# A change to a kernel

A Trainium2 kernel in Tile for eight cores. Each change is traced through the code before it is run; then its result is given, and at the end why.

## The inputs

From the reference program:

~~~python
kernel_name = 'mk_conv_seq_d2_conv_nchw512_3912d8'
~~~

The reference program's inputs, by name, type and shape, before any split over the cores:

~~~text
x: bfloat16 [8, 512, 32, 32]
L0_conv_Wq: bfloat16 [512, 512]
L0_conv_bq: bfloat16 [512]
L0_conv_Wk: bfloat16 [512, 512]
L0_conv_bk: bfloat16 [512]
L0_conv_Wv: bfloat16 [512, 512]
L0_conv_bv: bfloat16 [512]
L0_conv_Wo: bfloat16 [512, 512]
L0_conv_bo: bfloat16 [512]
L0_conv_Wsp: bfloat16 [8, 512]
L0_conv_bsp: bfloat16 [8]
L0_conv_Wse1: bfloat16 [32, 512]
L0_conv_bse1: bfloat16 [32]
L0_conv_Wse2: bfloat16 [512, 32]
L0_conv_bse2: bfloat16 [512]
L0_conv_gamma: bfloat16 [512]
L0_conv_beta: bfloat16 [512]
L1_conv_PE: bfloat16 [32, 32, 32]
L1_conv_Wq: bfloat16 [256, 512]
L1_conv_bq: bfloat16 [256]
L1_conv_Wk: bfloat16 [256, 512]
L1_conv_bk: bfloat16 [256]
L1_conv_Wv: bfloat16 [512, 512]
L1_conv_bv: bfloat16 [512]
L1_conv_W1: bfloat16 [512, 512]
L1_conv_b1: bfloat16 [512]
L1_conv_W2: bfloat16 [512, 512]
L1_conv_b2: bfloat16 [512]
~~~

## The kernel

This version passes the check below.

~~~python
import math
from contextlib import ExitStack
import ml_dtypes
import numpy as np
from concourse import bass, mybir
from concourse.libnrt import PhysicalAddress, get_dma_mask_from_physical, logical_to_physical_core_id
BF = mybir.dt.bfloat16
F32 = mybir.dt.float32
AF = mybir.ActivationFunctionType
OP = mybir.AluOpType
AX = mybir.AxisListType
NT = 8
CT = 4
H = 8
def input_shard_spec():
    return {"x": (("core_a", "core_b", "hbm"), None, None, None)}
def _pool_tables():
    n = np.arange(1024)
    r, c = n // 32, n % 32
    pm = np.zeros((1024, 49), np.float32)
    up = np.zeros((49, 1024), np.float32)
    for i in range(7):
        r0, r1 = math.floor(i * 32 / 7), math.ceil((i + 1) * 32 / 7)
        for j in range(7):
            c0, c1 = math.floor(j * 32 / 7), math.ceil((j + 1) * 32 / 7)
            pm[(r >= r0) & (r < r1) & (c >= c0) & (c < c1), i * 7 + j] = 1.0
    cell = (r * 7 // 32) * 7 + (c * 7 // 32)
    up[cell, n] = 1.0
    return pm, up
SCALE0 = 0.125
SCALE1 = 1.0 / math.sqrt(32.0)
def send_piece(tc, cc, sem, dst_ap, src_ap, first, stores):
    for arm in tc.SwitchCoreId([mybir.EngineType.Pool, mybir.EngineType.SP], n=256):
        rank = arm.logical % 8
        if rank == 0:
            if first:
                cc.wait_entry_barrier(synchronizes=dst_ap(None))
            inc = 0
            for r in range(1, 8):
                src = logical_to_physical_core_id(arm.logical + r, arm.node_id_4, trn_type="TRN2")
                inc += bin(get_dma_mask_from_physical(src, arm.pa.phys)).count("1")
            cc.wait_inc(sem, inc, acquire=dst_ap(None))
            stores()
        else:
            dst = logical_to_physical_core_id(arm.logical - rank, arm.node_id_4, trn_type="TRN2")
            pa = PhysicalAddress.from_phys(dst, node_id=arm.node_id_4)
            cc.remote_dma(dst_ap(rank), src_ap, remote_sem=sem, pid=pa.pnc, routing_id=pa.rid,
                          dma_engine_mask=get_dma_mask_from_physical(arm.pa.phys, dst))
def kernel(tc, ins, outs):
    nc = tc.nc
    out = outs[0]
    pm_np, up_np = _pool_tables()
    pm_d = nc.inline_tensor(np.ascontiguousarray(pm_np.reshape(8, 128, 49).transpose(1, 0, 2)), name="pm_tab")
    up_d = nc.inline_tensor(up_np.astype(ml_dtypes.bfloat16), name="up_tab")
    id_d = nc.inline_tensor(np.eye(128).astype(ml_dtypes.bfloat16), name="id_tab")
    hm_np = np.zeros((128, 2), np.float32)
    for i in range(2):
        hm_np[(np.arange(128) % 64) // 32 == i, i] = 1.0
    hmask_d = nc.inline_tensor(hm_np, name="hmask_tab")
    def mm(*a, **k):
        return tc.keep_in_program_order(nc.tensor.matmul(*a, **k))
    def pin(inst, on=True):
        return tc.keep_in_program_order(inst) if on else inst
    def trn(*a):
        return tc.keep_in_program_order(nc.tensor.transpose(*a))
    with ExitStack() as es:
        cp = es.enter_context(tc.sbuf_pool(name="const", bufs=1))
        ep = es.enter_context(tc.sbuf_pool(name="epool", bufs=14))
        sp = es.enter_context(tc.sbuf_pool(name="small", bufs=2))
        ps_av = es.enter_context(tc.psum_pool(name="ps_av", bufs=1))
        ps0 = ExitStack()
        ps_s = ps0.enter_context(tc.psum_pool(name="ps_s0", bufs=2))
        ps_pj = ps0.enter_context(tc.psum_pool(name="ps_pj", bufs=2))
        def slot(dt=F32):
            return ps_s.tile([128, 2, 512] if dt == F32 else [128, 4, 512], dt, tag="s", name="s")
        bsrc = ["pj"]
        flip = [0]
        def bank(dt=F32):
            shape = [128, 1, 512] if dt == F32 else [128, 2, 512]
            if bsrc[0] == "pj":
                return ps_pj.tile(shape, dt, tag="pj", name="pj")
            if bsrc[0] == "av":
                flip[0] ^= 1
                return ps_av.tile(shape, dt, tag=f"av{flip[0]}", name="pj")
            return slot(dt)
        def accs():
            return [ps_av.tile([128, 512], F32, tag=f"av{j}", name=f"av{j}") for j in range(2)]
        xs = cp.tile([128, CT, 1024], BF, name="xs", tag="tx")
        xin = ins["x"].rearrange("b (t p) h w -> p (b t) (h w)", p=128)
        for t in range(CT):
            (nc.sync if t % 2 == 0 else nc.scalar).dma_start(out=xs[:, t, :], in_=xin[:, t, :])
        wse1 = cp.tile([32, 512], BF, name="wse1")
        nc.sync.dma_start(out=wse1[:], in_=ins["L0_conv_Wse1"][:, :])
        ident = cp.tile([128, 128], BF, name="ident")
        nc.scalar.dma_start(out=ident[:], in_=id_d[:, :])
        wse2 = cp.tile([128, CT, 32], BF, name="wse2")
        nc.scalar.dma_start(out=wse2[:], in_=ins["L0_conv_Wse2"].rearrange("(t p) j -> p t j", p=128))
        wT = {}
        for nm in ["L0_conv_Wq", "L0_conv_Wk", "L0_conv_Wv", "L0_conv_Wo", "L1_conv_Wq", "L1_conv_Wk",
                   "L1_conv_Wv", "L1_conv_W1", "L1_conv_W2"]:
            ro = ins[nm].shape[0]
            w = cp.tile([128, CT, ro], BF, name="wT_" + nm, tag="tw_" + nm)
            nc.sync.dma_start_transpose(out=w[:, :, :], in_=ins[nm][:, :])
            wT[nm] = w
        col = {}
        vcols = {}
        def load_vecs(tag, vecs):
            n = sum(k for _, k in vecs)
            vrow = cp.tile([n, 128], BF, name="vrow" + tag)
            o = 0
            for name, k in vecs:
                if k == 2:
                    for c in range(2):
                        for d in range(2):
                            nc.gpsimd.dma_start(out=vrow[o:o + 2, d * 64 + c * 32:d * 64 + c * 32 + 32],
                                                in_=ins[name].rearrange("(k c d e) -> c d k e", k=2, c=2, d=2)[c, d])
                else:
                    nc.gpsimd.dma_start(out=vrow[o:o + k, :], in_=ins[name].rearrange("(k p) -> k p", p=128))
                col[name] = (tag, o)
                o += k
            return vrow
        def turn_vecs(tag, vrow):
            n = vrow.shape[0]
            p = bank(BF)
            trn(p[:, 0, 0:n], vrow[:, :], ident[0:n, 0:n])
            vcols[tag] = cp.tile([128, n], F32, name="vcol" + tag)
            nc.vector.tensor_copy(vcols[tag][:], p[:, 0, 0:n])
        def vc(name, t, k=1):
            tag, o = col[name]
            return vcols[tag][:, o + t:o + t + k]
        def vcd(name, t):
            tag, o = col[name]
            return vcols[tag][:, bass.ds(t + o, 1)]
        vrow_a = load_vecs("a", [("L0_conv_bse2", 4), ("L0_conv_bq", 4), ("L0_conv_bk", 4)])
        bse1 = cp.tile([32, 1], BF, name="bse1")
        nc.gpsimd.dma_start(out=bse1[:], in_=ins["L0_conv_bse1"].rearrange("(p f) -> p f", f=1))
        wsp = cp.tile([8, 512], BF, name="wsp")
        nc.gpsimd.dma_start(out=wsp[:], in_=ins["L0_conv_Wsp"][:, :])
        rows = cp.tile([1, 512 * 2 + 8], BF, name="rows")
        nc.gpsimd.dma_start(out=rows[:, 1024:1032], in_=ins["L0_conv_bsp"].rearrange("(o f) -> o f", o=1))
        pm = cp.tile([128, NT, 49], F32, name="pm", tag="toT")
        nc.gpsimd.dma_start(out=pm[:], in_=pm_d[:, :, :])
        up = cp.tile([49, 1024], BF, name="up")
        nc.gpsimd.dma_start(out=up[:], in_=up_d[:, :])
        vrow_b = load_vecs("b", [("L0_conv_bv", 4), ("L0_conv_gamma", 4), ("L0_conv_beta", 4), ("L1_conv_b1", 4),
                                 ("L1_conv_b2", 4), ("L1_conv_bq", 2), ("L1_conv_bk", 2)])
        for i, nm in enumerate(["L0_conv_bo", "L1_conv_bv"]):
            nc.gpsimd.dma_start(out=rows[:, 512 * i:512 * (i + 1)], in_=ins[nm].rearrange("(o f) -> o f", o=1))
        hmask = cp.tile([128, 2], F32, name="hmask")
        nc.gpsimd.dma_start(out=hmask[:], in_=hmask_d[:, :])
        k1 = cp.tile([128, 2, 1024], BF, name="k1")
        def load_pe():
            for t in range(2):
                for j in range(4):
                    nc.gpsimd.dma_start(out=k1[32 * j:32 * j + 32, t, :], in_=ins["L1_conv_PE"].rearrange("d h w -> d (h w)"))
        load_pe()
        ones = cp.tile([1, 128], BF, name="ones")
        nc.vector.memset(ones[:], 1.0)
        onesc = cp.tile([128, 1], F32, name="onesc")
        nc.vector.memset(onesc[:], 1.0)
        e8 = cp.tile([1, 128], BF, name="e8")
        nc.vector.memset(e8[:], 0.0)
        nc.vector.memset(e8[:, 8:9], 1.0)
        xpow = cp.tile([128, 1], F32, name="xpow")
        nc.vector.memset(xpow[:], -0.5)
        mrow = cp.tile([128, 1024], BF, name="mrow")
        mv = cp.tile([128, CT, 128], BF, name="mv")
        psum_x = cp.tile([128, CT], F32, name="psum_x")
        xf = cp.tile([128, CT, 1024], BF, name="xf", tag="txf")
        for t in range(CT):
            nc.vector.tensor_scalar(xf[:, t, :], xs[:, t, :], 1.0, 0.0, OP.mult, OP.add, accum_out=psum_x[:, t:t + 1])
        w_ps = slot(BF)
        for t in range(CT):
            trn(w_ps[:, 0, t * 32:(t + 1) * 32], wse1[:, t * 128:(t + 1) * 128], ident[0:32, 0:32])
        for t in range(CT):
            trn(w_ps[0:32, 2, t * 128:(t + 1) * 128], wse2[:, t, :], ident[:, :])
        wse1T = cp.tile([128, CT, 32], BF, name="wse1T")
        nc.scalar.copy(wse1T[:], w_ps[:, 0, 0:128].rearrange("p (t k) -> p t k", t=CT))
        wse2T = cp.tile([32, 512], BF, name="wse2T")
        nc.scalar.copy(wse2T[:], w_ps[0:32, 2, :])
        turn_vecs("a", vrow_a)
        w3_ps = slot(BF)
        for t in range(CT):
            trn(w3_ps[:, 0, t * 8:t * 8 + 8], wsp[:, t * 128:(t + 1) * 128], ident[0:8, 0:8])
        wspT = cp.tile([128, CT, 8], BF, name="wspT")
        nc.scalar.copy(wspT[:], w3_ps[:, 0, 0:32].rearrange("p (t k) -> p t k", t=CT))
        pooled = cp.tile([128, CT], BF, name="pooled")
        nc.vector.tensor_scalar(pooled[:], psum_x[:], 1.0 / 1024, None, OP.mult)
        h_ps = slot()
        for t in range(CT):
            mm(h_ps[0:32, 0, 0:1], wse1T[:, t, :], pooled[:, t:t + 1], start=t == 0, stop=t == CT - 1)
        h1 = cp.tile([32, 1], BF, name="h1")
        nc.vector.tensor_scalar(h1[:], h_ps[0:32, 0, 0:1], bse1[:], 0.0, OP.add, OP.max)
        for t in range(CT):
            mm(h_ps[:, 1, t:t + 1], wse2T[:, t * 128:(t + 1) * 128], h1[:], start=True, stop=True)
        cw = cp.tile([128, CT], F32, name="cw")
        nc.vector.tensor_tensor(cw[:], h_ps[:, 1, 0:CT], vc("L0_conv_bse2", 0, 4), OP.add)
        nc.scalar.activation(cw[:], cw[:], AF.Tanh, scale=0.5)
        nc.vector.tensor_scalar(cw[:], cw[:], 0.5, 0.5, OP.mult, OP.add)
        for t in (0, 3, 1, 2):
            if t == 3:
                nc.scalar.activation(xf[:, t, :], xs[:, t, :], AF.Copy, scale=cw[:, t:t + 1])
            else:
                nc.vector.tensor_scalar(xf[:, t, :], xs[:, t, :], cw[:, t:t + 1], None, OP.mult)
        sp_ps = slot()
        for n in range(NT):
            for t in range(CT):
                mm(sp_ps[:, 0, n * 8:n * 8 + 8], xs[:, t, n * 128:(n + 1) * 128], wspT[:, t, :],
                   start=(n == 0 and t == 0), stop=False, skip_group_check=True)
        for n in range(NT):
            mm(sp_ps[:, 0, n * 8:n * 8 + 8], ones[:, 0:128], rows[:, 1024:1032], start=False, stop=True, skip_group_check=True)
        th = cp.tile([128, 64], F32, name="th")
        nc.scalar.activation(th[:], sp_ps[:, 0, 0:64], AF.Tanh, scale=0.5)
        mgb = cp.tile([49, 8], BF, name="mgb")
        mtok = cp.tile([128, NT, H], F32, name="mtok")
        minv = cp.tile([128, NT, H], F32, name="minv")
        def mask_cells():
            p = bank()
            for n in range(NT):
                mm(p[0:49, 0, 0:8], pm[:, n, :], th[:, n * 8:n * 8 + 8], start=n == 0, stop=n == NT - 1)
            nc.vector.tensor_scalar(mgb[:], p[0:49, 0, 0:8], 0.0, None, OP.is_gt)
        def mask_tokens():
            p = bank()
            for n in range(NT):
                mm(p[:, 0, n * 8:n * 8 + 8], up[:, n * 128:(n + 1) * 128], mgb[:], start=True, stop=True)
            nc.vector.tensor_copy(mtok[:], p[:, 0, 0:64].rearrange("p (n h) -> p n h", n=NT))
            nc.vector.tensor_copy(v0[:, :, :, 64:65], mtok[:].unsqueeze(3))
            nc.vector.tensor_scalar(minv[:], mtok[:], -1.0, 1.0, OP.mult, OP.add)
        def mask_rows():
            nc.vector.memset(mrow[:], 1.0)
            for c in range(2):
                p = bank()
                mm(p[0:8, 0, :], mgb[:], up[:, c * 512:(c + 1) * 512], start=True, stop=True)
                nc.vector.tensor_scalar(mrow[0:8, c * 512:(c + 1) * 512], p[0:8, 0, :], -1.0, 1.0, OP.mult, OP.add)
        qk0 = cp.tile([128, 2, CT, 1024], BF, name="qk0", tag="tqk0")
        q0, k0 = qk0[:, 0], qk0[:, 1]
        v01 = cp.tile([128, NT * H * 65 + NT * 512], BF, name="v01", tag="tv01")
        v0 = v01[:, 0:NT * H * 65].rearrange("p (m h d) -> p m h d", m=NT, h=H)
        v1 = v01[:, NT * H * 65:].rearrange("p (m c) -> p m c", m=NT)
        est = cp.tile([128, 16, 2, 512], BF, name="est", tag="tbig")
        X1 = cp.tile([128, CT, 1024], BF, name="X1")
        qz = cp.tile([128, 2, 2, 1024], BF, name="qz")
        oT = cp.tile([128, CT, 1024], BF, name="oT", tag="toT")
        u9 = cp.tile([128, 512], BF, name="u9")
        bvb = cp.tile([128, 512], BF, name="bvb")
        wqk1 = {}
        dens = cp.tile([128, 128], F32, name="dens")
        denall = dens[:, 0:64].rearrange("p (a t j n) -> p a t j n", a=2, t=CT, j=2)
        tot0 = dens[:, 64:96].rearrange("p (h m j) -> p h m j", h=CT, m=4)
        sum1 = dens[:, 96:128].rearrange("p (h m j) -> p h m j", h=CT, m=4)
        sum0 = cp.tile([128, CT, 4, 2, 2], F32, name="sum0")
        def hsl(a):
            return slice(a * 512, (a + 1) * 512)
        def proj0(p, b, dst, w, bn, t, c, act=False):
            for ct in range(CT):
                mm(p[:, b, :], wT[w][:, ct, t * 128:(t + 1) * 128], xf[:, ct, hsl(c)], start=ct == 0, stop=ct == CT - 1)
            yield
            if act:
                nc.scalar.activation(dst[:, t, hsl(c)], p[:, b, :], AF.Identity, bias=vc(bn, t))
            else:
                nc.vector.tensor_scalar(dst[:, t, hsl(c)], p[:, b, :], vc(bn, t), None, OP.add)
        def q_0(p, b, t, c, act=False):
            return proj0(p, b, q0, "L0_conv_Wq", "L0_conv_bq", t, c, act)
        def k_0(p, b, t, c, act=False):
            return proj0(p, b, k0, "L0_conv_Wk", "L0_conv_bk", t, c, act)
        def v_0(p, b, m):
            for ct in range(CT):
                mm(p[:, b, :], xf[:, ct, m * 128:(m + 1) * 128], wT["L0_conv_Wv"][:, ct, :], start=ct == 0, stop=ct == CT - 1)
            yield
            mb = mtok[:, m, :].unsqueeze(2).to_broadcast([128, H, 64])
            nc.vector.tensor_tensor(v0[:, m, :, 0:64], p[:, b, :].rearrange("p (h d) -> p h d", h=H), mb, OP.mult)
            vdone.add(m)
        vdone = set()
        def mean_rows(p, b):
            xmean = cp.tile([128, CT], BF, name="xmean")
            nc.vector.tensor_tensor(xmean[:], pooled[:], cw[:], OP.mult)
            for t in range(CT):
                for ct in range(CT):
                    mm(p[:, b, t:t + 1], wT["L0_conv_Wv"][:, ct, t * 128:(t + 1) * 128], xmean[:, ct:ct + 1],
                       start=ct == 0, stop=ct == CT - 1)
            yield
            nc.vector.memset(mv[:], 0.0)
            for t in range(CT):
                for j in range(2):
                    nc.vector.tensor_copy(mv[64 * j:64 * j + 64, t, 2 * t + j:2 * t + j + 1], p[64 * j:64 * j + 64, b, t:t + 1])
                nc.vector.tensor_copy(mv[:, t, 8:9], vc("L0_conv_bv", t))
        def u_rows(p, b):
            for ct in range(CT):
                mm(p[:, b, :], mv[:, ct, :], wT["L0_conv_Wo"][:, ct, :], start=ct == 0, stop=False)
            mm(p[:, b, :], e8[:], rows[:, 0:512], start=False, stop=True)
            yield
            nc.vector.tensor_copy(u9[:], p[:, b, :])
        def bv_rows(p, b):
            mm(p[:, b, :], ones[:, 0:128], rows[:, 512:1024], start=True, stop=True)
            yield
            nc.vector.tensor_copy(bvb[:], p[:, b, :])
        def prep_l1():
            for nm in ("L1_conv_Wq", "L1_conv_Wk"):
                w = cp.tile([128, CT, 256], BF, name="wp_" + nm)
                src = wT[nm][:].rearrange("p t (k c d e) -> p t k c d e", k=2, c=2, d=2)
                dst = w[:].rearrange("p t (k d c e) -> p t k d c e", k=2, c=2, d=2)
                for t in range(CT):
                    for k in range(2):
                        for c in range(2):
                            nc.gpsimd.tensor_copy(dst[:, t, k, :, c, :], src[:, t, k, c, :, :])
                wqk1[nm] = w
            start_qk()
        def start_qk():
            for t in range(2):
                for i in range(2):
                    nc.vector.tensor_scalar(qz[:, t, i, :], k1[:, t, :], vc("L1_conv_bq", t), hmask[:, i:i + 1], OP.add, OP.mult)
                nc.vector.tensor_scalar(k1[:, t, :], k1[:, t, :], vc("L1_conv_bk", t), None, OP.add)
        at = {}
        atT = {}
        yn = {}
        def half_tiles(a):
            at[a] = cp.tile([128, 4, 512], BF, name=f"at{a}", tag="tat")
            atT[a] = cp.tile([128, CT, 512], BF, name=f"atT{a}", tag=f"tatT{a}")
            yn[a] = cp.tile([128, 4, 512], BF, name=f"yn{a}", tag="tyn")
        def s_0(u):
            a, t, m = u
            s = slot()
            ms = slice(m * 128, (m + 1) * 128)
            for j in range(2):
                mm(s[:, j, :], k0[64 * j:64 * j + 64, t, ms], q0[64 * j:64 * j + 64, t, hsl(a)], start=True, stop=True)
            e = ep.tile([128, 2, 512], BF, tag="e", name="e")
            nc.scalar.activation(e[:], s[:], AF.Exp, scale=SCALE0)
            return e
        def av_0(a, t, m, e, av):
            for n in range(4):
                for j in range(2):
                    mm(av[j][:, n * 65:n * 65 + 65], e[:, j, n * 128:(n + 1) * 128], v0[:, m, 2 * t + j, :],
                       start=(m == 0 and n == 0), stop=m == NT - 1, skip_group_check=True)
        def fin_0(a, t, av):
            den = denall[:, a, t]
            mi = minv[:, 4 * a:4 * a + 4, 2 * t:2 * t + 2].rearrange("p n h -> p h n")
            mk = mtok[:, 4 * a:4 * a + 4, 2 * t:2 * t + 2].rearrange("p n h -> p h n")
            avv = [av[j][:, 0:260].rearrange("p (n d) -> p n d", n=4) for j in range(2)]
            r = sp.tile([128, 2, 4], F32, tag="r", name="r")
            for j in range(2):
                nc.vector.tensor_tensor(den[:, j], avv[j][:, :, 64], mi[:, j], OP.add)
            nc.vector.reciprocal(r[:], den)
            nc.vector.tensor_tensor(r[:], r[:], mk, OP.mult)
            for j in range(2):
                h = 2 * t + j
                nc.vector.tensor_tensor(at[a][:, :, h * 64:(h + 1) * 64], avv[j][:, :, 0:64],
                                        r[:, j].unsqueeze(2).to_broadcast([128, 4, 64]), OP.mult)
        def tr_at(p, b, a, t):
            for n in range(4):
                trn(p[:, b, n * 128:(n + 1) * 128], at[a][:, n, t * 128:(t + 1) * 128], ident[:])
            yield
            pin(nc.vector.tensor_copy(atT[a][:, t, :], p[:, b, :]), a == 1)
        def wo_ln(p, b, a, n):
            ns = slice((4 * a + n) * 128, (4 * a + n + 1) * 128)
            y = p[:, b, :]
            mm(y, mrow[:, ns], u9[:], start=True, stop=False, skip_group_check=True)
            for ct in range(CT):
                mm(y[:, ct * 128:(ct + 1) * 128], xf[:, ct, ns], ident[:], start=False, stop=False, skip_group_check=True)
            for ct in range(CT):
                mm(y, atT[a][:, ct, n * 128:(n + 1) * 128], wT["L0_conv_Wo"][:, ct, :], start=False, stop=ct == CT - 1, skip_group_check=True)
            yield
            yield from norm(y, yn[a][:, n, :], a == 1)
        def norm(y, dst, on=False):
            st = sp.tile([128, 6], F32, tag="st", name="st")
            pin(nc.vector.bn_stats(st[:], y), on)
            mvv = sp.tile([128, 2], F32, tag="mvv", name="mvv")
            pin(nc.vector.bn_aggr(mvv[:], st[:]), on)
            rs = sp.tile([128, 1], F32, tag="rs", name="rs")
            pin(nc.vector.tensor_scalar(rs[:], mvv[:, 1:2], 1e-5, None, OP.add), on)
            nc.gpsimd.tensor_tensor(rs[:], rs[:], xpow[:], OP.pow)
            yield
            pin(nc.vector.tensor_scalar(dst, y, mvv[:, 0:1], rs[:], OP.subtract, OP.mult), on)
        def tr_x1(p, b, a, ct):
            for n in range(4):
                trn(p[:, b, n * 128:(n + 1) * 128], yn[a][:, n, ct * 128:(ct + 1) * 128], ident[:])
            yield
            pin(nc.vector.tensor_scalar(X1[:, ct, hsl(a)], p[:, b, :], vc("L0_conv_gamma", ct), vc("L0_conv_beta", ct), OP.mult, OP.add), a == 1)
        def proj1(p, b, nm, t, c):
            for ct in range(CT):
                mm(p[:, b, :], wqk1[nm][:, ct, t * 128:(t + 1) * 128], X1[:, ct, hsl(c)], start=ct == 0, stop=ct == CT - 1)
        def q_1(p, b, t, c):
            proj1(p, b, "L1_conv_Wq", t, c)
            yield
            for i in range(2):
                qd = qz[:, t, i, hsl(c)]
                nc.vector.scalar_tensor_tensor(qd, p[:, b, :], hmask[:, i:i + 1], qd, OP.mult, OP.add)
        def k_1(p, b, t, c):
            proj1(p, b, "L1_conv_Wk", t, c)
            yield
            nc.vector.tensor_tensor(k1[:, t, hsl(c)], p[:, b, :], k1[:, t, hsl(c)], OP.add)
        def v_1(p, b, m):
            for ct in range(CT):
                mm(p[:, b, :], X1[:, ct, m * 128:(m + 1) * 128], wT["L1_conv_Wv"][:, ct, :], start=ct == 0, stop=ct == CT - 1)
            yield
            pin(nc.vector.tensor_tensor(v1[:, m, :], p[:, b, :], bvb[:], OP.add), m < 4)
        def s_1pair(hp, m, c, e):
            t, i = divmod(hp, 2)
            s = slot()
            ms = slice(m * 128, (m + 1) * 128)
            for j in range(2):
                mm(s[:, j, :], k1[64 * j:64 * j + 64, t, ms], qz[64 * j:64 * j + 64, t, i, hsl(c)], start=True, stop=True)
            nc.scalar.activation(e, s[:], AF.Exp, scale=SCALE1)
        def sums(hp, m, e, part):
            for j in range(2):
                jk = sp.tile([128, 512], BF, tag="jk", name="jk")
                nc.vector.tensor_scalar(jk[:], e[:, j, :], 1.0, 0.0, OP.mult, OP.add, accum_out=sum0[:, hp, m, j, part:part + 1])
        def s_1full(hp, m):
            t, i = divmod(hp, 2)
            ms = slice(m * 128, (m + 1) * 128)
            s = [slot(), slot()]
            for c in range(2):
                for j in range(2):
                    mm(s[j][:, c, :], k1[64 * j:64 * j + 64, t, ms], qz[64 * j:64 * j + 64, t, i, hsl(c)], start=True, stop=True)
            es_ = []
            for j in range(2):
                e = ep.tile([128, 2, 512], BF, tag="e", name="e")
                nc.scalar.activation(e[:], s[j][:], AF.Exp, scale=SCALE1, accum_out=sum1[:, hp, m - 4, j:j + 1])
                es_.append(e)
            return es_
        vn = {}
        def vscale0(hp):
            sm = sp.tile([128, 4, 2], F32, tag="sm", name="sm")
            nc.vector.tensor_tensor(tot0[:, hp], sum0[:, hp, :, :, 0], sum0[:, hp, :, :, 1], OP.add)
            nc.vector.reciprocal(sm[:], tot0[:, hp])
            w = cp.tile([128, 8, 2, 64], BF, tag="tw_L1_conv_W" + "qk"[hp % 2], name="vn")
            nc.vector.tensor_tensor(w[:, 0:4], v1[:, 0:4, hp * 128:(hp + 1) * 128].rearrange("p m (h d) -> p m h d", h=2),
                                    sm[:].unsqueeze(3).to_broadcast([128, 4, 2, 64]), OP.mult)
            vn[hp] = w
        def vscale1(hp, m):
            sm = sp.tile([128, 2], F32, tag="sm1", name="sm1")
            nc.vector.reciprocal(sm[:], sum1[:, hp, m - 4, :])
            nc.vector.tensor_tensor(vn[hp][:, m], v1[:, m, hp * 128:(hp + 1) * 128].rearrange("p (h d) -> p h d", h=2),
                                    sm[:].unsqueeze(2).to_broadcast([128, 2, 64]), OP.mult)
        def av_1(hp, m, ea, eb, av):
            for c in range(2):
                for j, e in enumerate((ea[c], eb[c])):
                    mm(av[c][64 * j:64 * j + 64, :], vn[hp][:, m, j, :], e, start=m == 0, stop=m == NT - 1)
        def fin_1(hp, c, av, act):
            (nc.scalar.copy if act else nc.vector.tensor_copy)(oT[:, hp, hsl(c)], av[c][:])
        def chunk(*work, dt=F32):
            if bsrc[0] != "s" and (dt == F32 or len(work) > 2):
                per = 1 if dt == F32 else 2
                for i in range(0, len(work), per):
                    p = bank(dt)
                    parts = [f(p, b, *args) for b, (f, *args) in enumerate(work[i:i + per])]
                    for g in parts:
                        next(g)
                    for g in parts:
                        for _ in g:
                            pass
                return
            p = bank(dt)
            parts = [f(p, b, *args) for b, (f, *args) in enumerate(work)]
            for g in parts:
                next(g)
            for g in parts:
                for _ in g:
                    pass
        half_tiles(0)
        L0U = [(a, t, m) for a in range(2) for t in range(CT) for m in range(NT)]
        held = {}
        def begin(key, *w, dt=F32):
            def run():
                p = bank(dt)
                held[key] = [f(p, b, *args) for b, (f, *args) in enumerate(w)]
                for g in held[key]:
                    next(g)
            return run
        def step(*keys):
            def run():
                for k in keys:
                    for g in held[k]:
                        next(g, None)
            return run
        def work(*w, dt=F32):
            return lambda: chunk(*w, dt=dt)
        bg = {
            0: [work((v_0, 0), (v_0, 1))],
            1: [work((k_0, 1, 0), (k_0, 1, 1))],
            2: [work((q_0, 1, 0), (v_0, 2))],
            3: [work((v_0, 3), (v_0, 4))],
            4: [work((v_0, 5),)],
            5: [work((v_0, 6), (k_0, 2, 0))],
            6: [work((v_0, 7), (k_0, 2, 1))],
            7: [work((q_0, 2, 0),)],
            8: [work((k_0, 3, 0),), lambda: turn_vecs("b", vrow_b)],
            9: [work((k_0, 3, 1),), prep_l1],
            10: [work((q_0, 3, 0),)],
            12: [mask_rows, work((tr_at, 0, 0), (tr_at, 0, 1), dt=BF)],
            13: [work((q_0, 0, 1),)],
            14: [work((mean_rows,),), work((bv_rows,),)],
            15: [work((u_rows,),)],
            16: [lambda: half_tiles(1), work((q_0, 1, 1),)],
            17: [work((tr_at, 0, 2), (tr_at, 0, 3), dt=BF)],
            18: [work((wo_ln, 0, 0),)],
            19: [work((wo_ln, 0, 1),)],
            20: [work((wo_ln, 0, 2),)],
            21: [work((wo_ln, 0, 3),)],
            22: [work((q_0, 2, 1),)],
            23: [work(*[(tr_x1, 0, ct) for ct in range(CT)], dt=BF)],
            24: [work((k_1, 0, 0),)],
            25: [work((q_1, 0, 0),)],
            26: [work((q_0, 3, 1),)],
            27: [work((k_1, 1, 0),)],
            28: [work((q_1, 1, 0),)],
            29: [work((tr_at, 1, 0), (tr_at, 1, 1), dt=BF), work((v_1, 0),)],
            30: [work((tr_at, 1, 2), dt=BF), work((v_1, 1),)],
            32: [begin("v", (v_1, 2), (v_1, 3))],
            33: [work((tr_at, 1, 3), dt=BF), step("v")],
            34: [begin(0, (wo_ln, 1, 0)), begin(1, (wo_ln, 1, 1)), step(0, 1, 0, 1)],
            35: [lambda: bsrc.__setitem__(0, "s"), begin(2, (wo_ln, 1, 2), (wo_ln, 1, 3)), step(2, 2),
                 lambda: bsrc.__setitem__(0, "av")],
            36: [],
            37: [work(*[(tr_x1, 1, ct) for ct in range(CT)], dt=BF)],
            38: [work((q_1, 0, 1),)],
            40: [work((k_1, 0, 1),), work((v_1, 4),)],
            41: [work((v_1, 5),)],
            42: [work((v_1, 6),), work((v_1, 7),)],
            43: [work((q_1, 1, 1),)],
            45: [work((k_1, 1, 1),)],
        }
        def pump(i):
            for f in bg.pop(i, ()):
                f()
        pend = []
        cur = {}
        def do_av0(limit, keep):
            n = 0
            while pend and n < limit and len(pend) > keep and pend[0][2] in vdone:
                a, t, m, e = pend.pop(0)
                if m == 0:
                    if n:
                        pump(ses)
                    cur["av"] = accs()
                av_0(a, t, m, e, cur["av"])
                if m == NT - 1:
                    fin_0(a, t, cur["av"])
                n += 1
        ses = 0
        chunk((q_0, 0, 0), (k_0, 0, 0, True))
        for s_i in range(32):
            for u in L0U[2 * s_i:2 * s_i + 2]:
                pend.append((*u, s_0(u)))
            if s_i == 0:
                mask_cells()
                chunk((k_0, 0, 1, True),)
                mask_tokens()
            do_av0(3, 2)
            pump(ses)
            ses += 1
        ps0.close()
        ps_s = es.enter_context(tc.psum_pool(name="ps_s1", bufs=3))
        bsrc[0] = "s"
        for s_i in range(8):
            if s_i >= 2:
                pump(ses)
            for k in range(2):
                hp, m = divmod(2 * s_i + k, 4)
                s_1pair(hp, m, 0, est[:, hp * 4 + m])
            do_av0(2, 0)
            if s_i < 2:
                pump(ses)
            if s_i == 0:
                bsrc[0] = "av"
            if s_i >= 6:
                for m in (2 * s_i - 12, 2 * s_i - 11):
                    sums(0, m, est[:, m], 0)
            ses += 1
        assert not pend
        eb = {}
        def av_step(hp, m):
            a0, a1 = (est[:, hp * 4 + m], eb[hp, m]) if m < 4 else eb[hp, m]
            if m < 4:
                av_1(hp, m, (a0[:, 0, :], a1[:, 0, :]), (a0[:, 1, :], a1[:, 1, :]), cur["av"])
            else:
                av_1(hp, m, (a0[:, 0, :], a0[:, 1, :]), (a1[:, 0, :], a1[:, 1, :]), cur["av"])
        for hp in range(CT):
            for s_i in range(2):
                for m in (2 * s_i, 2 * s_i + 1):
                    e = ep.tile([128, 2, 512], BF, tag="e", name="e")
                    s_1pair(hp, m, 1, e[:])
                    eb[hp, m] = e
                    sums(hp, m, e, 1)
                if hp:
                    av_step(hp - 1, 4 + s_i)
                pump(ses)
                ses += 1
            vscale0(hp)
            for m in range(4, 8):
                eb[hp, m] = s_1full(hp, m)
                vscale1(hp, m)
                if hp and m < 6:
                    av_step(hp - 1, m + 2)
                if m == 5:
                    pump(ses)
                    bsrc[0] = "s"
                    if hp:
                        for c in range(2):
                            fin_1(hp - 1, c, cur["av"], False)
                    cur["av"] = accs()
                if hp < CT - 1:
                    sums(hp + 1, m - 4, est[:, hp * 4 + m], 0)
                for mm_ in ({6: (0, 1, 2), 7: (3, 4, 5)} if hp == CT - 1 else {6: (0, 1), 7: (2, 3)}).get(m, ()):
                    av_step(hp, mm_)
                pump(ses)
                ses += 1
        mj = sp.tile([1, 1], F32, tag="mj", name="mj")
        tc.keep_in_program_order(nc.scalar.activation(mj[:], xpow[0:1, :], AF.Mish))
        w1p = slot()
        def w1_q0(cts):
            for ct in cts:
                for oc in range(CT):
                    mm(w1p[:, oc // 2, (oc % 2) * 256:(oc % 2) * 256 + 256], wT["L1_conv_W1"][:, ct, oc * 128:(oc + 1) * 128],
                       oT[:, ct, 0:256], start=ct == 0 and oc % 2 == 0, stop=ct == CT - 1, skip_group_check=True)
        ea, ebb = eb[CT - 1, 6]
        av_1(CT - 1, 6, (ea[:, 0, :], ea[:, 1, :]), (ebb[:, 0, :], ebb[:, 1, :]), cur["av"])
        w1_q0(range(CT - 1))
        ea, ebb = eb[CT - 1, 7]
        av_1(CT - 1, 7, (ea[:, 0, :], ea[:, 1, :]), (ebb[:, 0, :], ebb[:, 1, :]), cur["av"])
        assert not bg, bg
        for qt, f in enumerate((nc.vector.tensor_copy, nc.vector.tensor_copy, nc.scalar.copy, nc.scalar.copy)):
            f(oT[:, CT - 1, qt * 256:(qt + 1) * 256], cur["av"][qt // 2][:, (qt % 2) * 256:(qt % 2) * 256 + 256])
        tc.keep_in_program_order(nc.tensor.addr_align(256, 0, 0))
        w1_q0((CT - 1,))
        good = cp.tile([128, 128], F32, name="good")
        cnt = cp.tile([128, 1], F32, name="cnt")
        nc.vector.tensor_scalar(good[:], dens[:], 1e-25, None, OP.is_ge)
        nc.vector.scalar_tensor_tensor(good[:], dens[:], 1e25, good[:], OP.is_le, OP.mult, accum_out=cnt[:])
        fp = slot()
        mm(fp[0:1, 0, 0:1], cnt[:], onesc[:], start=True, stop=True)
        flag = cp.tile([1, 1], mybir.dt.int32, name="flag")
        nc.vector.tensor_scalar(flag[:], fp[0:1, 0, 0:1], 16383.5, None, OP.is_lt)
        def safe_all():
            ssb = cp.tile([128, 1024], F32, name="ssb", tag="tw_L0_conv_Wq")
            e2 = cp.tile([128, 2, 1024], BF, name="e2", tag="tw_L0_conv_Wk")
            e, eT = e2[:, 0, :], e2[:, 1, :]
            fa, fb, fc, fd = (x[:].rearrange("p a n -> p (a n)") for x in (at[1], yn[1], atT[0], atT[1]))
            kst, xst, hst = fa[:, 0:1024], fa[:, 1024:1536], fa[:, 1536:2048]
            bm = [fb[:, 0:1024], fb[:, 1024:2048]]
            vst = fc[:, 0:1040].rearrange("p (m j d) -> p m j d", m=NT, j=2)
            qst, ob, mst, kmb = (fc[:, 1040 + 128 * k:1168 + 128 * k] for k in range(4))
            ynb, xb, qs2 = fd[:, 0:512], fd[:, 512:1024], fd[:, 1024:2048]
            wst = fb[:, 0:512]
            def flat(ap):
                return ap.rearrange("p a n -> p (a n)")
            def four(ap):
                return ap.rearrange("p (a n) -> p a n", a=CT)
            load_pe()
            start_qk()
            with tc.For_i(0, CT) as t:
                nc.scalar.copy(kst, k0[:, bass.ds(t, 1), :].rearrange("p a n -> p (a n)"))
                nc.vector.tensor_copy(vst, v0[:, :, bass.ds(2 * t, 2), :])
                for j in range(2):
                    nc.vector.tensor_scalar(ob, ident[:, bass.ds(2 * t + j, 1)].to_broadcast([128, 128]), -8e9, None, OP.mult)
                    p = slot()
                    for c in range(2):
                        mm(p[:, c, :], ob, mrow[:, hsl(c)], start=True, stop=True)
                    nc.vector.tensor_copy(bm[j], flat(p[:]))
                with tc.For_i(0, NT) as n:
                    nc.scalar.copy(qst, flat(q0[:, bass.ds(t, 1), bass.ds(n * 128, 128)]))
                    for j in range(2):
                        rw = slice(64 * j, 64 * j + 64)
                        s = slot()
                        for c in range(2):
                            mm(s[:, c, :], qst[rw], kst[rw, hsl(c)], start=True, stop=True)
                        nc.vector.tensor_tensor(ssb[:], flat(s[:]), bm[j], OP.add)
                        mx = sp.tile([128, 1], F32, tag="mx", name="mx")
                        nc.vector.tensor_reduce(mx[:], ssb[:], AX.X, OP.max)
                        nc.vector.tensor_scalar(mx[:], mx[:], -SCALE0, None, OP.mult)
                        nc.scalar.activation(e, ssb[:], AF.Exp, bias=mx[:], scale=SCALE0)
                        pt = slot(BF)
                        for mb in range(NT):
                            trn(pt[:, mb // 4, (mb % 4) * 128:(mb % 4) * 128 + 128], e[:, mb * 128:(mb + 1) * 128], ident[:])
                        nc.vector.tensor_copy(eT, flat(pt[:, 0:2, :]))
                        o = accs()[0]
                        for mb in range(NT):
                            mm(o[:, 0:65], eT[:, mb * 128:(mb + 1) * 128], vst[:, mb, j, :], start=mb == 0, stop=mb == NT - 1)
                        r = sp.tile([128, 1], F32, tag="rr", name="rr")
                        nc.vector.tensor_tensor(r[:], o[:, 64:65], flat(minv[:, bass.ds(n, 1), bass.ds(2 * t + j, 1)]), OP.add)
                        nc.vector.reciprocal(r[:], r[:])
                        nc.vector.tensor_tensor(r[:], r[:], flat(mtok[:, bass.ds(n, 1), bass.ds(2 * t + j, 1)]), OP.mult)
                        nc.vector.tensor_scalar(ob[:, 64 * j:64 * j + 64], o[:, 0:64], r[:], None, OP.mult)
                    pt = slot(BF)
                    trn(pt[:, 0, 0:128], ob, ident[:])
                    nc.vector.tensor_copy(hm[:, bass.ds(t, 1), bass.ds(n * 128, 128)], pt[:, 0:1, 0:128])
            with tc.For_i(0, NT) as n:
                ns = bass.ds(n * 128, 128)
                nc.scalar.copy(four(xst), xf[:, :, ns])
                nc.scalar.copy(four(hst), hm[:, :, ns])
                nc.scalar.copy(mst, mrow[:, ns])
                y = slot()[:, 0, :]
                mm(y, mst, u9[:], start=True, stop=False, skip_group_check=True)
                for ct in range(CT):
                    mm(y[:, ct * 128:(ct + 1) * 128], xst[:, ct * 128:(ct + 1) * 128], ident[:], start=False, stop=False, skip_group_check=True)
                for ct in range(CT):
                    mm(y, hst[:, ct * 128:(ct + 1) * 128], wT["L0_conv_Wo"][:, ct, :], start=False, stop=ct == CT - 1, skip_group_check=True)
                for _ in norm(y, ynb):
                    pass
                pt = slot(BF)
                for ct in range(CT):
                    trn(pt[:, 0, ct * 128:(ct + 1) * 128], ynb[:, ct * 128:(ct + 1) * 128], ident[:])
                for ct in range(CT):
                    nc.vector.tensor_scalar(xb[:, ct * 128:(ct + 1) * 128], pt[:, 0, ct * 128:(ct + 1) * 128],
                                            vc("L0_conv_gamma", ct), vc("L0_conv_beta", ct), OP.mult, OP.add)
                nc.scalar.copy(X1[:, :, ns], four(xb))
                p = slot()
                for w, nm in enumerate(("L1_conv_Wq", "L1_conv_Wk")):
                    for t in range(2):
                        for ct in range(CT):
                            mm(p[:, 0, (2 * w + t) * 128:(2 * w + t) * 128 + 128], wqk1[nm][:, ct, t * 128:(t + 1) * 128],
                               xb[:, ct * 128:(ct + 1) * 128], start=w + t + ct == 0, stop=ct == CT - 1, skip_group_check=True)
                for ct in range(CT):
                    mm(p[:, 1, :], xb[:, ct * 128:(ct + 1) * 128], wT["L1_conv_Wv"][:, ct, :], start=ct == 0, stop=ct == CT - 1)
                pq, pk = (p[:, 0, 256 * w:256 * w + 256].rearrange("p (t n) -> p t n", t=2) for w in range(2))
                for i in range(2):
                    qd = qz[:, :, i, ns]
                    nc.vector.scalar_tensor_tensor(qd, pq, hmask[:, i:i + 1], qd, OP.mult, OP.add)
                nc.vector.tensor_tensor(k1[:, :, ns], pk, k1[:, :, ns], OP.add)
                nc.vector.tensor_tensor(v1[:, bass.ds(n, 1), :], p[:, 1:2, :], bvb[:].unsqueeze(1), OP.add)
            qv = qz[:].rearrange("p t i n -> p (t i) n")
            with tc.For_i(0, 2) as t:
                nc.scalar.copy(kst, flat(k1[:, bass.ds(t, 1), :]))
                with tc.For_i(0, 2) as i:
                    nc.scalar.copy(qs2, flat(qv[:, bass.ds(2 * t + i, 1), :]))
                    nc.vector.memset(ssb[:], 0.0)
                    with tc.For_i(0, NT) as m:
                        nc.scalar.copy(kmb, kst[:, bass.ds(m * 128, 128)])
                        for j in range(2):
                            s = slot()
                            for c in range(2):
                                mm(s[:, c, :], kmb[64 * j:64 * j + 64], qs2[64 * j:64 * j + 64, hsl(c)], start=True, stop=True)
                            mx = sp.tile([128, 1], F32, tag="mx", name="mx")
                            nc.vector.tensor_reduce(mx[:], flat(s[:]), AX.X, OP.max)
                            nc.vector.tensor_scalar(mx[:], mx[:], -SCALE1, None, OP.mult)
                            sm = sp.tile([128, 1], F32, tag="rr", name="rr")
                            nc.scalar.activation(e2[:, j, :], flat(s[:]), AF.Exp, bias=mx[:], scale=SCALE1, accum_out=sm[:])
                            nc.vector.reciprocal(sm[:], sm[:])
                            nc.vector.tensor_scalar(ob[:, 64 * j:64 * j + 64], flat(v1[:, bass.ds(m, 1), bass.ds((4 * t + 2 * i + j) * 64, 64)]),
                                                    sm[:], None, OP.mult)
                        o = slot()
                        for j in range(2):
                            for c in range(2):
                                mm(o[64 * j:64 * j + 64, c, :], ob[:, 64 * j:64 * j + 64], e2[:, j, hsl(c)], start=True, stop=True)
                        nc.vector.tensor_tensor(ssb[:], ssb[:], flat(o[:]), OP.add)
                    nc.vector.tensor_copy(flat(oT[:, bass.ds(2 * t + i, 1), :]), ssb[:])
            for w, src in (("L1_conv_W1", oT), ("L1_conv_W2", hm)):
                with tc.For_i(0, CT) as oc:
                    nc.vector.tensor_copy(four(wst), wT[w][:, :, bass.ds(oc * 128, 128)])
                    p = slot()
                    for ct in range(CT):
                        mm(p[:, 0, :], wst[:, ct * 128:(ct + 1) * 128], src[:, ct, 0:512], start=ct == 0, stop=ct == CT - 1)
                    if src is oT:
                        nc.scalar.activation(flat(hm[:, bass.ds(oc, 1), 0:512]), p[:, 0, :], AF.Mish, bias=vcd("L1_conv_b1", oc))
                    else:
                        nc.vector.scalar_tensor_tensor(flat(fin[0][:, bass.ds(oc, 1), :]), p[:, 0, 0:256], vcd("L1_conv_b2", oc),
                                                       flat(X1[:, bass.ds(oc, 1), 0:256]), OP.add, OP.add)
        hm = cp.tile([128, CT, 1024], BF, name="hm", tag="tx")
        fin01 = cp.tile([128, 2, CT, 256], BF, name="fin01", tag="tw_L0_conv_Wv")
        fin = [fin01[:, 0], fin01[:, 1]]
        big = cp.tile([128, 2, 7, CT, 256], BF, name="recv01", tag="tbig")
        rt = [[ep.tile([128, CT, 256], BF, tag="e", name="recv") for _ in range(7)] for _ in range(2)]
        recv = [[big[:, q, r] for r in range(7)] for q in range(2)] + [[x[:] for x in q] for q in rt]
        def quarter(w, src, qt, ocs, evac):
            p = slot()
            qs = slice(qt * 256, (qt + 1) * 256)
            for ct in range(CT):
                for i, oc in enumerate(ocs):
                    mm(p[:, i // 2, (i % 2) * 256:(i % 2) * 256 + 256], wT[w][:, ct, oc * 128:(oc + 1) * 128], src[:, ct, qs],
                       start=ct == 0 and i % 2 == 0, stop=ct == CT - 1, skip_group_check=True)
            for i, oc in enumerate(ocs):
                evac(oc, qs, p[:, i // 2, (i % 2) * 256:(i % 2) * 256 + 256])
        def w1(qt):
            quarter("L1_conv_W1", oT, qt, range(CT), lambda oc, qs, po: nc.scalar.activation(
                hm[:, oc, qs], po, AF.Mish, bias=vc("L1_conv_b1", oc)))
        def w2(qt, ocs=range(CT)):
            quarter("L1_conv_W2", hm, qt, ocs, lambda oc, qs, po: nc.vector.scalar_tensor_tensor(
                fin[qt][:, oc, :], po, vc("L1_conv_b2", oc), X1[:, oc, qs], OP.add, OP.add))
        with tc.collective(replica_groups=[list(range(8))], shared_outs=[big[:]] + [x[:] for q in rt for x in q], sems=6) as cc:
            npiece = [0]
            def send(qt, ocs=range(CT)):
                qs = slice(qt * 256, (qt + 1) * 256)
                os_ = slice(ocs[0], ocs[-1] + 1)
                def stores():
                    for r in range(8):
                        nc.sync.dma_start(
                            out=out[r].rearrange("(t p) h w -> p t (h w)", p=128)[:, os_, qs],
                            in_=fin[qt][:, os_] if r == 0 else recv[qt][r - 1][:, os_])
                def dst(rank):
                    if rank is None:
                        return [big[:, qt, :, os_]] if qt < 2 else [x[:, os_] for x in recv[qt]]
                    return recv[qt][rank - 1][:, os_].rearrange("p t n -> p (t n)")
                send_piece(tc, cc, cc.sems[npiece[0]], dst, fin[qt][:, os_].rearrange("p t n -> p (t n)"), npiece[0] == 0, stores)
                npiece[0] += 1
            for oc in range(CT):
                nc.scalar.activation(hm[:, oc, 0:256], w1p[:, oc // 2, (oc % 2) * 256:(oc % 2) * 256 + 256],
                                     AF.Mish, bias=vc("L1_conv_b1", oc))
            w2(0, (0, 1))
            w2(0, (2, 3))
            w1(1)
            bad = nc.values_load(flag[0:1, 0:1], min_val=0, max_val=1,
                                 skip_runtime_bounds_check_because="the flag is a comparison result, 0 or 1")
            with tc.If(bad > 0, preferred_fallthrough_block=False):
                safe_all()
            fin23 = cp.tile([128, 2, CT, 256], BF, name="fin23", tag="tat")
            fin += [fin23[:, 0], fin23[:, 1]]
            send(0, (0, 1))
            send(0, (2, 3))
            w2(1, (0, 1))
            w2(1, (2, 3))
            send(1)
            w1(2)
            w1(3)
            w2(2, (0, 1))
            w2(2, (2, 3))
            send(2)
            w2(3, (0, 1))
            send(3, (0, 1))
            w2(3, (2, 3))
            send(3, (2, 3))
~~~

## The check

Each version is built for the chip and then run in the instruction-level simulator with its race detector on. The run must end, and the outputs must be finite and agree with the reference within bounds. A version can fail by a data race, a semaphore race, a deadlock, NaN or inf, wrong values, a read of memory that it has not written, or a refusal by the build. The simulator fills memory that was never written with NaN and refuses most reads of bytes that still belong to an earlier tile. Tile gives a tile its slot at its first write; tiles of one tag take their slots in the order in which the code first writes them, while other ready work may be reordered; a deadlock over slots is found when the kernel is built.

## Change 1, to the kernel above

~~~diff
--- before.py
+++ after.py
@@ -374,7 +374,8 @@
             for n in range(4):
                 trn(p[:, b, n * 128:(n + 1) * 128], yn[a][:, n, ct * 128:(ct + 1) * 128], ident[:])
             yield
-            pin(nc.vector.tensor_scalar(X1[:, ct, hsl(a)], p[:, b, :], vc("L0_conv_gamma", ct), vc("L0_conv_beta", ct), OP.mult, OP.add), a == 1)
+            eng = nc.gpsimd if a == 1 and ct % 2 else nc.vector
+            pin(eng.tensor_scalar(X1[:, ct, hsl(a)], p[:, b, :], vc("L0_conv_gamma", ct), vc("L0_conv_beta", ct), OP.mult, OP.add), a == 1)
         def proj1(p, b, nm, t, c):
             for ct in range(CT):
                 mm(p[:, b, :], wqk1[nm][:, ct, t * 128:(t + 1) * 128], X1[:, ct, hsl(c)], start=ct == 0, stop=ct == CT - 1)
~~~

### Trace

1. The diff has one hunk, in `tr_x1`. The evacuation `nc.vector.tensor_scalar(X1[:, ct, hsl(a)], p[:, b, :], ...)` becomes `eng.tensor_scalar(...)` with `eng = nc.gpsimd if a == 1 and ct % 2 else nc.vector`. It touches the source bank `p` (a bf16 tile from `bank(BF)`), the destination `X1`, and the column scalars `vc("L0_conv_gamma", ct)` and `vc("L0_conv_beta", ct)`. Shapes, tags, semaphores and indices stay as they were.

2. Which calls take the new branch? `tr_x1` is scheduled twice: at `23: [work(*[(tr_x1, 0, ct) for ct in range(CT)], dt=BF)]` and at `37: [work(*[(tr_x1, 1, ct) for ct in range(CT)], dt=BF)]`. For a = 0 the condition is false at every ct, so all four evacuations stay on the vector engine. For a = 1, ct = 0 gives `0`, hence vector; ct = 1 gives gpsimd; ct = 2 gives vector; ct = 3 gives gpsimd. Two instructions move.

3. Is entry 37 really traced? The first loop runs `ses` from 0 to 31. The second runs eight trips, `ses` 32 to 39; at s_i = 5, `ses` is 37 and `if s_i >= 2: pump(ses)` pops 37. The later `assert not bg, bg` also demands that every entry was popped. The moved instructions are therefore built in the main path, not under the `tc.If`.

4. In which memory does `p` live at that point? At s_i = 0 of the second loop `if s_i == 0: bsrc[0] = "av"` is set; entry 35 sets `"s"` for its own work and then `bsrc.__setitem__(0, "av")`. So at 37 `bsrc[0]` is `"av"`. In `chunk`, `bsrc[0] != "s"` holds and `len(work) > 2` holds with four items, so `per` is 2 for BF. The items are taken as (ct 0, ct 1) and (ct 2, ct 3), with `p = bank(dt)` each time.

5. `bank(BF)` with `"av"` flips and returns `ps_av.tile(shape, dt, tag=f"av{flip[0]}", name="pj")` with shape [128, 2, 512] in bf16: 2 × 512 × 2 = 2048 bytes, one bank. `ps_av` is `tc.psum_pool(name="ps_av", bufs=1)`, so the tile is PSUM. The transposes write `p[:, b, n * 128:(n + 1) * 128]`, which TensorE can only put in PSUM. With ct = 1 the b is 1, with ct = 3 the b is 1 as well. The gpsimd operand is `p[:, 1, :]`, 512 bf16 elements of a PSUM bank.

6. Could a copy stand between? The generator transposes, yields, then reads `p[:, b, :]` directly; no SBUF staging tile is written. Nor is the engine chosen by the builder: `nc.gpsimd` is explicit, not `nc.any`, so no rerouting applies.

7. Is that operand legal for GpSimd? The Trainium skill's PSUM page says that GpSimd can neither read nor write PSUM, and that any GpSimd op with a PSUM operand fails the back end's verifier with "GPSIMD Instructions cannot access PSUM". The other gpsimd arithmetic in the kernel is consistent: `nc.gpsimd.tensor_tensor(rs[:], rs[:], xpow[:], OP.pow)` uses SBUF tiles from `sp` and `cp`, and `nc.gpsimd.tensor_copy(dst[...], src[...])` in `prep_l1` copies between `cp` tiles. The moved pair are the only GpSimd instructions with a PSUM source.

8. Are the remaining operands sound? `X1` is `cp.tile([128, CT, 1024], BF, ...)`, SBUF. `vcols["b"]` is an F32 SBUF tile [128, n], written by `turn_vecs("b", vrow_b)` at entry 8, well ahead of 37. The two [128, 1] scalars share float32. These close; only the `in_` operand does not.

9. Would ordering be at fault otherwise? The later readers of `X1` (`q_1`, `k_1`, `v_1` at 38 onward, and `w2`) get their dependence from tile accesses, and Tile generates the semaphores across engines. `pin` wraps with `tc.keep_in_program_order` on the instruction of whichever engine issued it; within gpsimd the only effect is its order. No cycle is visible: the two pool instructions wait on the transposes and nothing ahead of them waits on X1 half 1.

10. The one fault is met before any run: two GpSimd `tensor_scalar` instructions, for ct = 1 and ct = 3 of half 1, read a PSUM tile. It is certain on every schedule, since the operands are fixed when the code is traced. The forecast is a refusal by the build over an operand the engine cannot reach; wrong values or a bad read would need the instruction to be accepted first.

Verdict before the run: the build refuses it (chance of passing: 2 in 100).

### Result

The version was refused by the build.

~~~text
ValueError: I-1783 (InstTensorScalarPtr): ins[0], tensor 'pj_1773', is in PSUM, which the Pool engine (nc.gpsimd) cannot read or write, and the compiler refuses it. Issue this instruction on nc.vector or nc.scalar, or give it a tensor in SBUF
~~~

## Trying a fix

Steps 5 and 7 found it: `pj_1773`, `ins[0]` of I-1783, is the PSUM tile `p` that the `nc.gpsimd` branch reads. An engine with PSUM access must take the odd-`ct` evacuations; `nc.scalar` still keeps them off the vector engine, without a staging copy.

~~~diff
--- before.py
+++ after.py
@@ -375,6 +375,8 @@
                 trn(p[:, b, n * 128:(n + 1) * 128], yn[a][:, n, ct * 128:(ct + 1) * 128], ident[:])
             yield
-            eng = nc.gpsimd if a == 1 and ct % 2 else nc.vector
-            pin(eng.tensor_scalar(X1[:, ct, hsl(a)], p[:, b, :], vc("L0_conv_gamma", ct), vc("L0_conv_beta", ct), OP.mult, OP.add), a == 1)
+            if a == 1 and ct % 2:
+                pin(nc.scalar.activation(X1[:, ct, hsl(a)], p[:, b, :], AF.Identity, bias=vc("L0_conv_beta", ct), scale=vc("L0_conv_gamma", ct)))
+            else:
+                pin(nc.vector.tensor_scalar(X1[:, ct, hsl(a)], p[:, b, :], vc("L0_conv_gamma", ct), vc("L0_conv_beta", ct), OP.mult, OP.add), a == 1)
         def proj1(p, b, nm, t, c):
             for ct in range(CT):
~~~

ScalarE can read the bank, and `AF.Identity` with gamma as scale and beta as bias gives the same affine map into `X1`. No tile or byte is added. The new risks are a vector and a scalar read of one bank, which Tile serializes, and two kept ScalarE instructions among the exponentials; they wait only on earlier transposes, so no cycle is expected. Rounding may differ slightly, which the bounds should absorb. Chance of passing: 93 in 100.

The patched version passed the check.

The build accepts the patched version and the check passes, though it was not run on a chip. The patch cures the fault: ScalarE may read the bank. It gives up Pool as the engine, not the move off the vector engine. The forecast's "they wait only on earlier transposes" is too narrow: each also waits for the gamma and beta columns, and for the vector read of the same bank, which Tile keeps apart.

## Why change 1 failed

GpSimd has no PSUM access at all, by the message and by the Trainium skill's page on PSUM, so a tile from a `psum_pool` may be evacuated only by VectorE or ScalarE. Before the change all four evacuations in `tr_x1` named `nc.vector`, which reads PSUM, and that choice alone protected these lines.

On a chip. The build refuses this version, so no program exists and nothing reaches a chip.

The trace in hindsight. The trace's forecast was right. Step 7 decided it, after steps 4 and 5 had placed `p` in a `ps_av` tile; all three hold. The tensor name in the message fits the tile of step 5, though `bank` names the tiles of `ps_pj` so too; the message confirms that the tile is in PSUM, and the raise by the build confirms the refusal that step 10 forecasts, though it names only one of the two instructions. The refusal left steps 8 and 9, on the scalars and the ordering, open. The pass of the patched version supports the scalars of step 8, which it uses with the same columns; what step 9 says of Pool instructions stays untested, since the patched version does not have them there.

To carry over. When an instruction is moved to `nc.gpsimd`, trace each of its operands back to the pool that made it; a tile from a `psum_pool` is refused there, even when the destination and the scalars are in SBUF.
